# Relational layers: root product and bias moved into the PSUM accumulator, transposed inputs kept in SBUF, accumulator evacuation split over two engines

A Trainium2 kernel in raw Bass, reviewed for correctness before it was run.

## The reference

~~~python
import numpy as np
import jax
import jax.numpy as jnp
def _softmax(x, axis=-1):
    return jax.nn.softmax(x, axis=axis)
def _gelu(x):
    return jax.nn.gelu(x, approximate=True)
def _silu(x):
    return jax.nn.silu(x)
def _sigmoid(x):
    return jax.nn.sigmoid(x)
def _layernorm(x, axis=-1, eps=1e-05):
    m = jnp.mean(x, axis=axis, keepdims=True)
    v = jnp.var(x, axis=axis, keepdims=True)
    return (x - m) / jnp.sqrt(v + eps)
def _scatter_add(tgt, idx, src, axis=0):
    return tgt.at[idx].add(src)
def _segment_sum(src, seg, n):
    return jax.ops.segment_sum(src, seg, n)
kernel_name = 'mk_gnn_resnorm_d2_gnn_r32_40d893'
def setup_inputs(seed: int=0):
    np.random.seed(seed)
    _w = jnp.asarray
    def _rec_inputs():
        import jax
        import jax.numpy as jnp
        _gk = jax.random.key(seed)
        x = -0.0003713 + 1 * jax.random.normal(jax.random.fold_in(_gk, 1), (3125, 128), jnp.float32)
        src = jax.random.randint(jax.random.fold_in(_gk, 2), (100000,), 0, 3125, jnp.int32)
        dst = jnp.minimum((3125 * jax.random.uniform(jax.random.fold_in(_gk, 3), (100000,)) ** 2.0).astype(jnp.int32), 99999)
        _o = jnp.argsort(dst, stable=True)
        src = src[_o]
        dst = dst[_o]
        edge_attr_64 = -5.16925e-05 + 1.00005 * jax.random.normal(jax.random.fold_in(_gk, 11), (100000, 64), jnp.float32)
        edge_type_8 = jax.random.randint(jax.random.fold_in(_gk, 13), (100000,), 0, 8, jnp.int32)
        return (x, src, dst, edge_attr_64, edge_type_8)
    x, src, dst, edge_attr_64, edge_type_8 = _rec_inputs()
    def _L0_gnn_setup():
        import jax, jax.numpy as jnp
        import numpy as np
        N_NODES = 3125
        N_EDGES = 50000
        IN_CH = 128
        OUT_CH = 128
        EDGE_DIM = 64
        key = jax.random.key(seed)
        ks = jax.random.split(key, 7)
        x = jax.random.normal(ks[0], (N_NODES, IN_CH), dtype=jnp.float32)
        edge_index = jax.random.randint(ks[1], (2, N_EDGES), 0, N_NODES, dtype=jnp.int64)
        edge_attr = jax.random.normal(ks[2], (N_EDGES, EDGE_DIM), dtype=jnp.float32)
        lim1 = 1.0 / np.sqrt(IN_CH)
        W_lin = jax.random.uniform(ks[3], (IN_CH, OUT_CH), minval=-lim1, maxval=lim1, dtype=jnp.float32)
        b_lin = jax.random.uniform(ks[4], (OUT_CH,), minval=-lim1, maxval=lim1, dtype=jnp.float32)
        lim2 = 1.0 / np.sqrt(EDGE_DIM)
        W_edge = jax.random.uniform(ks[5], (EDGE_DIM, OUT_CH), minval=-lim2, maxval=lim2, dtype=jnp.float32)
        b_edge = jax.random.uniform(ks[6], (OUT_CH,), minval=-lim2, maxval=lim2, dtype=jnp.float32)
        return {'x': x, 'edge_index': edge_index, 'edge_attr': edge_attr, 'W_lin': W_lin, 'b_lin': b_lin, 'W_edge': W_edge, 'b_edge': b_edge}
    _L0_gnn_all = _L0_gnn_setup()
    _L0_gnn_in = {k: v for k, v in _L0_gnn_all.items() if k in ('W_lin', 'b_lin', 'W_edge', 'b_edge')}
    del _L0_gnn_all
    def _L1_gnn_setup():
        import jax, jax.numpy as jnp
        import numpy as np
        N = 3125
        E = 18750
        R = 8
        F = 128
        H = 128
        def rgcn_conv(x, src, dst, etype, W, root, bias):
            n, r = (x.shape[0], W.shape[0])
            msg = x[src]
            seg = dst * r + etype
            sums = jax.ops.segment_sum(msg, seg, num_segments=n * r)
            cnt = jax.ops.segment_sum(jnp.ones((src.shape[0],), dtype=x.dtype), seg, num_segments=n * r)
            h = (sums / jnp.maximum(cnt, 1.0)[:, None]).reshape(n, r, -1)
            return jnp.einsum('nrf,rfo->no', h, W) + x @ root + bias
        key = jax.random.key(seed)
        ks = jax.random.split(key, 12)
        s = 0.05
        x = jax.random.normal(ks[0], (N, F), dtype=jnp.float32)
        edge_index = jax.random.randint(ks[1], (2, E), 0, N, dtype=jnp.int64)
        edge_type = jnp.sort(jax.random.randint(ks[2], (E,), 0, R, dtype=jnp.int64))
        return {'x': x, 'edge_index': edge_index, 'edge_type': edge_type, 'W1': jax.random.normal(ks[3], (R, F, H), dtype=jnp.float32) * s, 'root1': jax.random.normal(ks[4], (F, H), dtype=jnp.float32) * s, 'b1': jax.random.normal(ks[5], (H,), dtype=jnp.float32) * s, 'W2': jax.random.normal(ks[6], (R, H, H), dtype=jnp.float32) * s, 'root2': jax.random.normal(ks[7], (H, H), dtype=jnp.float32) * s, 'b2': jax.random.normal(ks[8], (H,), dtype=jnp.float32) * s, 'W3': jax.random.normal(ks[9], (R, H, H), dtype=jnp.float32) * s, 'root3': jax.random.normal(ks[10], (H, H), dtype=jnp.float32) * s, 'b3': jax.random.normal(ks[11], (H,), dtype=jnp.float32) * s}
    _L1_gnn_all = _L1_gnn_setup()
    _L1_gnn_in = {k: v for k, v in _L1_gnn_all.items() if k in ('W1', 'root1', 'b1', 'W2', 'root2', 'b2', 'W3', 'root3', 'b3')}
    del _L1_gnn_all
    return {'x': x, 'src': src, 'dst': dst, 'edge_attr_64': edge_attr_64, 'edge_type_8': edge_type_8, 'L0_gnn_W_lin': _L0_gnn_in['W_lin'], 'L0_gnn_b_lin': _L0_gnn_in['b_lin'], 'L0_gnn_W_edge': _L0_gnn_in['W_edge'], 'L0_gnn_b_edge': _L0_gnn_in['b_edge'], 'L1_gnn_W1': _L1_gnn_in['W1'], 'L1_gnn_root1': _L1_gnn_in['root1'], 'L1_gnn_b1': _L1_gnn_in['b1'], 'L1_gnn_W2': _L1_gnn_in['W2'], 'L1_gnn_root2': _L1_gnn_in['root2'], 'L1_gnn_b2': _L1_gnn_in['b2'], 'L1_gnn_W3': _L1_gnn_in['W3'], 'L1_gnn_root3': _L1_gnn_in['root3'], 'L1_gnn_b3': _L1_gnn_in['b3']}
def reference(x, src, dst, edge_attr_64, edge_type_8, L0_gnn_W_lin, L0_gnn_b_lin, L0_gnn_W_edge, L0_gnn_b_edge, L1_gnn_W1, L1_gnn_root1, L1_gnn_b1, L1_gnn_W2, L1_gnn_root2, L1_gnn_b2, L1_gnn_W3, L1_gnn_root3, L1_gnn_b3):
    import jax
    import jax.numpy as jnp
    def _L0_gnn_ref(x, edge_index, edge_attr, W_lin, b_lin, W_edge, b_edge):
        import jax, jax.numpy as jnp
        import numpy as np
        N_NODES = 3125
        N_EDGES = 50000
        IN_CH = 128
        OUT_CH = 128
        EDGE_DIM = 64
        h = x @ W_lin + b_lin
        row, col = (edge_index[0], edge_index[1])
        x_j = h[col]
        msg = x_j + (edge_attr @ W_edge + b_edge)
        aggr = jax.ops.segment_sum(msg, row, num_segments=h.shape[0])
        return jax.nn.relu(aggr)
    def _L1_gnn_ref(x, edge_index, edge_type, W1, root1, b1, W2, root2, b2, W3, root3, b3):
        import jax, jax.numpy as jnp
        import numpy as np
        N = 3125
        E = 18750
        R = 8
        F = 128
        H = 128
        def rgcn_conv(x, src, dst, etype, W, root, bias):
            n, r = (x.shape[0], W.shape[0])
            msg = x[src]
            seg = dst * r + etype
            sums = jax.ops.segment_sum(msg, seg, num_segments=n * r)
            cnt = jax.ops.segment_sum(jnp.ones((src.shape[0],), dtype=x.dtype), seg, num_segments=n * r)
            h = (sums / jnp.maximum(cnt, 1.0)[:, None]).reshape(n, r, -1)
            return jnp.einsum('nrf,rfo->no', h, W) + x @ root + bias
        src, dst = (edge_index[0], edge_index[1])
        u = jax.nn.relu(rgcn_conv(x, src, dst, edge_type, W1, root1, b1))
        u = jax.nn.relu(rgcn_conv(u, src, dst, edge_type, W2, root2, b2))
        return rgcn_conv(u, src, dst, edge_type, W3, root3, b3)
    edge_index = jnp.stack([src, dst])
    x = _layernorm(x + _L0_gnn_ref(x, edge_index, edge_attr_64, L0_gnn_W_lin, L0_gnn_b_lin, L0_gnn_W_edge, L0_gnn_b_edge), axis=-1)
    x = _layernorm(x + _L1_gnn_ref(x, edge_index, edge_type_8, L1_gnn_W1, L1_gnn_root1, L1_gnn_b1, L1_gnn_W2, L1_gnn_root2, L1_gnn_b2, L1_gnn_W3, L1_gnn_root3, L1_gnn_b3), axis=-1)
    return x
_drawn_inputs = setup_inputs
def setup_inputs(seed=0):
    import zlib
    import numpy as np
    out = dict(_drawn_inputs(seed))
    spreads = {}
    factors = {}
    for name, (base, spread) in spreads.items():
        noise = np.random.default_rng([zlib.crc32(name.encode()), seed]).standard_normal(out[name].shape)
        drawn = base * np.exp(spread * noise) if base else spread * noise
        out[name] = jnp.asarray(drawn.astype(out[name].dtype))
    for name, factor in factors.items():
        out[name] = (out[name] * factor).astype(out[name].dtype)
    return out
~~~

## The kernel before

This version passed the check below.

Parts that the change does not touch are left out, as marked.

~~~python
from contextlib import ExitStack
import concourse.bass as bass
from concourse import mybir
F32 = mybir.dt.float32
F16 = mybir.dt.float16
I32 = mybir.dt.int32
ALU = mybir.AluOpType
ACT = mybir.ActivationFunctionType
AX = mybir.AxisListType
ET = mybir.EngineType
P = 128
D = 128
EA = 64
R = 8
EPS = 1e-5
CH = 8
CLAMPED = "a count of window starts at or before the tile, less one, cannot leave 0..NW-1"
def ds(start, size):
    return bass.ds(start, size)
def gnn_resnorm(nc, x, src, dst, edge_attr, edge_type, W_lin, b_lin, W_edge, b_edge, W1, root1, b1,
                W2, root2, b2, W3, root3, b3, out):
    N = x.shape[0]
    E = src.shape[0]
    NW = -(-N // P)
    LAST = N - (NW - 1) * P
    COLS = -(-E // (P * CH * 2)) * CH * 2
    FULL = E - (P - 1) * COLS
    EC = COLS // CH
    TC = -(-(E // P + NW) // CH)
    TILES = TC * CH
    HT = TILES // 2
    HC = COLS // 2
    SLOTS = TILES * P
    EA1 = EA + 1
    SUM = D + EA1
    META = 3
    ZB = 8
    SPARE = TILES - (E + P - 1) // P
    PAY = EA + META
    FREE = 4095
    FREE_WIN = FREE >> 7
    CB = 11
    NB = 4
    LEAD = 14
    PACE = COLS * NB // (EC - LEAD) // NB * NB
# ... lines 46 to 50 left out
    with ctx:
        def sb(name, shape, dt=F32):
            return ctx.enter_context(nc.sbuf_tensor(name, shape, dt))
        def sem(name):
            return ctx.enter_context(nc.semaphore(name))
        slot_rows = nc.dram_tensor("slot_rows", [SLOTS + NW * P + COLS, PAY], F32).ap()
        slot_blocks = slot_rows.rearrange("(b r) f -> b (r f)", r=P // ZB)
        y_table = [nc.dram_tensor(f"y_table{l}", [NW * P * R, D], F32).ap() for l in range(3)]
# ... lines 59 to 122 left out
        late_a = in_win[:, :].bitcast(F32)
        late_b = count_to[:, :].bitcast(F32)
        sel_f = late_a[:, 0:2048].rearrange("p (b k m) -> p b k m", b=2, k=CH)
        sel_sT = late_a[:, 2048:3072].rearrange("p (b m) -> p b m", b=2)
        sel_s = late_a[:, 3072:4096].bitcast(F16).rearrange("p (b k m) -> p b k m", b=2, k=CH)
        CS = CH * (D + PAY)
        slots = [late_a[:, 4096 + b * CS:4096 + (b + 1) * CS] for b in range(NB - 1)] + [last_slots[:, :]]
        slots = [s.rearrange("p (k f) -> p k f", k=CH) for s in slots]
        rows = late_a[:, 4096:6144].rearrange("p (b k f) -> p b k f", b=2, k=CH)
        h = late_a[:, 6144:6144 + NW * D]
        sort_h = late_a[:, 4096:4096 + NB * (4 * P + TILES + NW * R) // 2].bitcast(F16)
        cuts = [0]
        for width in (P, 2 * P, TILES, P, NW * R):
            cuts.append(cuts[-1] + NB * width)
        sel_lo, sel_lo_hi, sel_hi, sel_dst, sel_wt = (
            sort_h[:, a:z].rearrange("p (b m) -> p b m", b=NB) for a, z in zip(cuts, cuts[1:]))
        assert 4096 + (NB - 1) * CS <= 9344 and 4096 + cuts[-1] // 2 <= 9344
        sums = late_b[:, 0:NW * SUM]
        rooted = late_b[:, 0:NW * D]
        y_st = late_b[:, NW * D:NW * D + 2 * R * D].rearrange("p (b f) -> p b f", b=2)
        hT = late_b[:, NW * D + 2 * R * D:NW * D + 2 * R * D + 4 * P].rearrange("p (b f) -> p b f", b=2)
        nodes = late_b[:, 5760:5760 + NW * D]
        assert NW * D + 2 * R * D + 4 * P == 5760 and 5760 + NW * D <= NW * COLS // 2
        win_st = late_a[:, 9344:9344 + 2 * SUM].rearrange("p (b f) -> p b f", b=2)
        assert 6144 + NW * D == 9344 and 9344 + 2 * SUM <= NW * COLS // 2
        assert 2 * CH * P == 2048
        w_lin = sb("w_lin", [P, D])
        w_ea = sb("w_ea", [EA1, D])
        b_two = sb("b_two", [EA1, 2, D])
        WR = (R + 1) * D
        w_rel = [meta[:, 0:WR], meta[:, WR:2 * WR],
                 raw[:, :, :].rearrange("p a c -> p (a c)").bitcast(F32)[:, 0:WR]]
        bias = [sb(f"bias{l}", [P, D]) for l in range(3)]
        ps = ctx.enter_context(nc.psum_tensor("ps", [P, 8, 512], F32))
        ps_flat = ps[:, :, :].rearrange("p a b -> p (a b)")
        ACC = -(-NW * D // 512)
        TRN = [ps[:, 4 + half, 0:256].bitcast(F16) for half in range(2)]
        LOOK = ps[:, 6, 0:CH * R]
        assert ACC == 7 and 2 * SUM <= 512 and CH == 8
        names = ("tails_set iota_made zeros_made pool_const src_in dst_in type_in x_in w_in spare_cleared to_clear_made last_cleared "
                 "dve_step mask_made scan_made behind_made half_made rows_made counts_ready offsets_ready term_made term_added "
                 "start_turned started_made windows_made meta_made staged lo_picked codes_made "
                 "hi_picked sort_used slots_made slots_used idx_made sel_made picks_made turned "
                 "turned_copied pair_made tile_added looked looked_used w_step weighted "
                 "bias_made nodes_cleared chunk_begun n_staged h_staged n_turned n_copied n_made n_taken n_stat bn_step sd_made h_made h_turned "
                 "h_copied y_made y_taken_act y_taken_dve l_idx_made l_sel_made l_chunk_used "
                 "summed out_made out_in")
        S = {n: sem(n) for n in names.split()}
        ea_in_sem = [sem(f"ea_loaded{i}") for i in range(2)]
        scattered = [sem(f"scattered{i}") for i in range(NB)]
        slots_in = [sem(f"slots_in{i}") for i in range(NB)]
        gathered = [sem(f"gathered{i}") for i in range(NB)]
        l_gathered = [sem(f"l_gathered{i}") for i in range(2)]
        y_written = [sem(f"y_written{i}") for i in range(2)]
        NCONST = 8
        block = ctx.enter_context(nc.Block())
        def wait_used(eng, semaphore, value):
            if not (isinstance(value, int) and value == 0):
                eng.wait_ge(semaphore, value)
        def in_turns(eng, n, body, turns=2):
            for i in range(turns):
                body(i, i, 0)
            with eng.Fori(1, n // turns) as j:
                for b in range(turns):
                    body(turns * j + b, b, j)
            for i in range(n // turns * turns, n):
                body(i, i % turns, i // turns)
        def in_turns_ahead(eng, n, early, late, turns=2):
            early(0, 0, 0)
            for i in range(turns):
                early(i + 1, (i + 1) % turns, (i + 1) // turns)
                late(i, i, 0)
            with eng.Fori(1, n // turns) as j:
                for b in range(turns):
                    early(turns * j + b + 1, (b + 1) % turns, j + (b + 1) // turns)
# ... lines 198 to 200 left out
        def _(sp):
# ... lines 202 to 209 left out
            edges(2, edge_type, S["type_in"])
            attr_by_col = bass.AP(tensor=edge_attr.tensor, offset=edge_attr.offset,
                                  ap=[[COLS * EA, P], [1, COLS * EA]])
            def load_attr(i, par, parts):
# ... lines 214 to 220 left out
            sp.dma_start(slot_rows[SLOTS - SPARE * P:SLOTS, :].rearrange("(p i) f -> p (i f)", p=P).rearrange(
                "p (i f) -> p i f", f=SPARE * PAY // 2),
                zeros[:, 0:SPARE * PAY // 2].unsqueeze(1).to_broadcast([P, 2, SPARE * PAY // 2])
                ).then_inc(S["spare_cleared"], 16)
            with sp.Fori(1, FULL // CH // 2) as j:
                for par in range(2):
                    load_attr(2 * j + par, par, ((0, P),))
            with sp.Fori(FULL // CH // 2, EC // 2) as j:
                for par in range(2):
                    load_attr(2 * j + par, par, ((0, 112), (112, P - 1)))
            def load_x():
                sp.wait_ge(S["nodes_cleared"], 1)
                sp.dma_start(nodes[:, 0:(NW - 1) * D].rearrange("p (w f) -> p w f", f=D),
                             x[0:(NW - 1) * P, :].rearrange("(w p) f -> p w f", p=P)).then_inc(S["x_in"], 16)
                sp.dma_start(nodes[0:LAST, (NW - 1) * D:NW * D], x[(NW - 1) * P:N, :]).then_inc(S["x_in"], 16)
            def load_weights():
                sp.dma_start(w_lin[:, :], W_lin).then_inc(S["w_in"], 16)
                sp.dma_start(w_ea[0:EA, :], W_edge).then_inc(S["w_in"], 16)
                for i, b in enumerate((b_lin, b_edge)):
                    sp.dma_start(b_two[EA:EA1, i, :], b.rearrange("(a f) -> a f", a=1)).then_inc(S["w_in"], 16)
                for l, (W, root, b) in enumerate(((W1, root1, b1), (W2, root2, b2), (W3, root3, b3))):
                    sp.dma_start(w_rel[l][:, 0:R * D].rearrange("f (r o) -> f r o", r=R),
                                 W.rearrange("r f o -> f r o")).then_inc(S["w_in"], 16)
                    sp.dma_start(w_rel[l][:, R * D:(R + 1) * D], root).then_inc(S["w_in"], 16)
                    sp.dma_start(bias[l][:, :], b.rearrange("(a f) -> a f", a=1).to_broadcast([P, D])
                                 ).then_inc(S["w_in"], 16)
            load_x()
            for b in range(NB):
                sp.wait_ge(scattered[b], 16 * CH * -(-(EC - b) // NB))
            sp.wait_ge(S["sort_used"], COLS + NB)
            def load_slots(i, b, n):
                sp.wait_ge(S["slots_used"], i + 1)
                sp.dma_start(slots[b][:, :, D:D + PAY],
                             slot_chunks[ds(i, 1), :, :, :].squeeze(0)
                             ).then_inc(slots_in[b], 16)
                if isinstance(i, int) and i == NB - 1:
                    load_weights()
            in_turns(sp, TC, load_slots, NB)
            for l in range(3):
                def store_y(w, par, n):
                    sp.wait_ge(S["y_taken_act"], w + (l * NW + 3))
                    sp.wait_ge(S["y_taken_dve"], w + (l * NW + 3))
                    sp.dma_start(y_rows[l][ds(w * P, P), :], y_st[:, par, :]).then_inc(y_written[par], 16)
                in_turns(sp, NW, store_y)
            sp.wait_ge(S["out_made"], 1)
            sp.dma_start(out[0:(NW - 1) * P, :].rearrange("(w p) f -> p w f", p=P),
# ... lines 267 to 270 left out
        def _(pool):
            nc.gpsimd.memset(raw[:, :, FULL:COLS], FREE).then_inc(S["tails_set"], 1)
            nc.gpsimd.iota(iota[:, :], pattern=[[1, TILES]], base=0, channel_multiplier=0,
                           allow_small_or_imprecise_dtypes=True).then_inc(S["iota_made"], 1)
            nc.gpsimd.memset(zeros[:, :], 0.0).then_inc(S["zeros_made"], 1)
            nc.gpsimd.memset(ones[:, :], 1.0).then_inc(S["pool_const"], 1)
            nc.gpsimd.memset(meta[:, :], 1.0).then_inc(S["pool_const"], 1)
            nc.gpsimd.iota(iota_h[:, :], pattern=[[1, TILES]], base=0, channel_multiplier=0,
                           allow_small_or_imprecise_dtypes=True).then_inc(S["pool_const"], 1)
            nc.gpsimd.iota(iota1[:, :], pattern=[[1, P]], base=1, channel_multiplier=0,
                           allow_small_or_imprecise_dtypes=True).then_inc(S["pool_const"], 1)
            pool.wait_ge(S["pool_const"], 4)
            nc.gpsimd.affine_select(out=ident[:, :], in_=ones[:, :], compare_op=ALU.is_equal, fill=0.0, base=0,
                                    pattern=[[1, P]], channel_multiplier=-1).then_inc(S["pool_const"], 1)
            nc.gpsimd.affine_select(out=ident_h[:, :], in_=ones[:, :], compare_op=ALU.is_equal, fill=0.0,
                                    base=0, pattern=[[1, P]], channel_multiplier=-1
                                    ).then_inc(S["pool_const"], 1)
            nc.gpsimd.affine_select(out=before[:, :], in_=ones[:, :], compare_op=ALU.is_gt, fill=0.0, base=0,
                                    pattern=[[1, P]], channel_multiplier=-1).then_inc(S["pool_const"], 1)
            nc.gpsimd.memset(eps[:, :], EPS).then_inc(S["pool_const"], 1)
            pool.wait_ge(S["zeros_made"], 1)
            pool.wait_ge(S["spare_cleared"], 16)
            pool.wait_ge(S["to_clear_made"], 1)
            for k in range(ZB):
                nc.gpsimd.indirect_dma_start(
                    out=slot_blocks, out_offset=bass.IndirectOffsetOnAxis(ap=clear_idx[0:NW, k:k + 1], axis=0),
                    in_=zeros[0:NW, :], in_offset=None).then_inc(S["last_cleared"], 16)
            pool.wait_ge(S["last_cleared"], 16 * ZB)
            def scatter(i, b, n):
                pool.wait_ge(S["staged"], 3 * i + 9)
                pool.sem_inc(S["chunk_begun"], 1)
                for k in range(CH):
                    nc.gpsimd.indirect_dma_start(
                        out=slot_rows, out_offset=bass.IndirectOffsetOnAxis(ap=row_st[:, b, k:k + 1], axis=0),
                        in_=stage[:, b, PAY * k:PAY * (k + 1)], in_offset=None).then_inc(scattered[b], 16)
            in_turns(pool, EC, scatter, NB)
            def gather_x(i, b, n):
                pool.wait_ge(S["idx_made"], i + 1)
                pool.sem_inc(S["chunk_begun"], 1)
                for k in range(CH):
                    nc.gpsimd.indirect_dma_start(
                        out=slots[b][:, k, 0:D], out_offset=None, in_=x,
                        in_offset=bass.IndirectOffsetOnAxis(ap=idx_st[:, b, k:k + 1], axis=0)
                        ).then_inc(gathered[b], 16)
            in_turns(pool, TC, gather_x, NB)
            pool.wait_ge(S["tile_added"], TILES + CH)
            def stage_sums(w, par, n):
                pool.wait_ge(S["n_turned"], w + 1)
                nc.gpsimd.tensor_copy(win_st[:, par, :], sums[:, ds(w * SUM, SUM)]
                                      ).then_inc(S["n_staged"], 1)
            in_turns(pool, NW, stage_sums)
            for l in range(3):
                if l:
                    pool.wait_ge(S["h_made"], NW + ACC * l)
                def stage_h(w, par, n):
                    if l == 0:
                        pool.wait_ge(S["h_made"], w + 1)
                    pool.wait_ge(S["h_turned"], w + (l * NW + 1))
                    nc.gpsimd.tensor_copy(win_st[:, par, 0:D], (h if l else nodes)[:, ds(w * D, D)]
                                          ).then_inc(S["h_staged"], 1)
                in_turns(pool, NW, stage_h)
                pool.wait_ge(y_written[0], 16 * (NW // 2 + 1) * (l + 1))
                pool.wait_ge(y_written[1], 16 * (NW // 2) * (l + 1))
                def gather_y(i, par, n):
                    pool.wait_ge(S["l_idx_made"], i + (l * TC + 1))
                    pool.wait_ge(S["l_chunk_used"], i + (l * TC + 1))
                    pool.sem_inc(S["chunk_begun"], 1)
                    for k in range(CH):
                        nc.gpsimd.indirect_dma_start(
                            out=rows[:, par, k, :], out_offset=None, in_=y_table[l],
                            in_offset=bass.IndirectOffsetOnAxis(ap=idx_st[:, par, k:k + 1], axis=0)).then_inc(l_gathered[par], 16)
                in_turns(pool, TC, gather_y)
        @block.scalar
        def _(act):
            act.sem_inc(S["staged"], 6)
            act.sem_inc(S["y_taken_act"], 2)
            def copy(o, i, func=ACT.Copy, **kw):
                return nc.scalar.activation(o, i, func, **kw)
            def build_rows(i, par, loaded, b, n):
                act.wait_ge(ea_in_sem[par], 32 * loaded + 32)
                wait_used(act, scattered[b], 16 * CH * n)
                st = stage[:, b, :].rearrange("p (k f) -> p k f", f=PAY)
                copy(st[:, :, 0:EA], ea_in[:, par, :].rearrange("p (k f) -> p k f", f=EA)
                     ).then_inc(S["staged"], 1)
                if isinstance(i, int) and i == 0:
                    act.wait_ge(S["meta_made"], 1)
                copy(st[:, :, EA:PAY], meta[:, ds(i * CH * META, CH * META)].rearrange("p (k f) -> p k f", f=META)
                     ).then_inc(S["staged"], 1)
                if isinstance(i, int) and i == 0:
                    act.wait_ge(S["rows_made"], 1)
                copy(row_st[:, b, :], row_of[:, ds(i * CH, CH)]).then_inc(S["staged"], 1)
            def weigh_codes(c, b):
                act.wait_ge(S["lo_picked"], c + 1)
                for q, code in enumerate((code_hi, code_lo)):
                    ins = copy(sel_lo_hi[:, b, q * P:(q + 1) * P], sel_lo[:, b, :], scale=code[:, ds(c, 1)])
                ins.then_inc(S["codes_made"], 1)
            act.wait_ge(S["pool_const"], NCONST)
            copy(half_h[:, :], ident[:, :], scale=0.5).then_inc(S["half_made"], 1)
            for i in range(LEAD):
                build_rows(i, i % 2, i // 2, i % NB, i // NB)
            with act.Fori(0, (EC - LEAD) // NB) as j:
                for q in range(NB):
                    build_rows(j * NB + (LEAD + q), (LEAD + q) % 2, 2 * j + (LEAD + q) // 2,
                               (LEAD + q) % NB, j + (LEAD + q) // NB)
                    for k in range(PACE // NB * q, PACE // NB * (q + 1)):
                        weigh_codes(j * PACE + k, k % NB)
            with act.Fori((EC - LEAD) // NB * PACE // NB, COLS // NB) as j:
                for b in range(NB):
                    weigh_codes(NB * j + b, b)
            def make_idx(i, b, n):
                act.wait_ge(slots_in[b], 16 * n + 16)
                copy(idx_st[:, b, :], slots[b][:, :, D + EA + 2]).then_inc(S["idx_made"], 1)
            def copy_turned(i, b, n):
                for half in range(2):
                    act.wait_ge(S["turned"], 2 * i + half + 1)
                    act.wait_ge(S["looked"], 2 * i + half + 1)
                    copy(sel_sT[:, half, :], TRN[half]).then_inc(S["turned_copied"], 1)
            in_turns_ahead(act, TC, make_idx, copy_turned, NB)
            def copy_turned_sums(w, par, n):
                act.wait_ge(S["n_turned"], w + 3)
                act.wait_ge(S["n_made"], w + 1)
                copy(hT[:, par, 0:P], ps[:, par, 0:P])
                copy(hT[0:EA1, par, P:2 * P], ps[0:EA1, par, P:2 * P]).then_inc(S["n_copied"], 1)
            in_turns(act, NW, copy_turned_sums)
            def root_of_var(k):
                act.wait_ge(S["bn_step"], NW * (k + 1))
                nc.scalar.activation(rstd[:, :], mv[:, :].rearrange("p (w t) -> p w t", t=2)[:, :, 1],
                                     ACT.Sqrt, bias=eps[:, 0:1]).then_inc(S["sd_made"], 1)
            root_of_var(0)
            for l in range(3):
                def copy_hT(w, par, n):
                    act.wait_ge(S["h_turned"], w + (l * NW + 3))
                    act.wait_ge(S["y_made"], w + (l * NW + 1))
                    copy(hT[:, par, 0:P], ps[:, par, 0:P], ACT.Relu if l else ACT.Copy
                         ).then_inc(S["h_copied"], 1)
                def take_y(w, par, n):
                    act.wait_ge(S["y_made"], w + (l * NW + 3))
                    wait_used(act, y_written[par], 16 * n + 16 * l * (NW // 2 + 1 - par))
                    copy(y_st[:, par, 0:512], ps[:, 2 + 3 * par, :]).then_inc(S["y_taken_act"], 1)
                in_turns_ahead(act, NW, copy_hT, take_y)
                def edge_idx(i, par, n):
                    wait_used(act, l_gathered[par], 16 * CH * n + 16 * CH * l * (TC // 2 + 1 - par))
                    copy(idx_st[:, par, :], slot_row[:, ds(i * CH, CH)]).then_inc(S["l_idx_made"], 1)
                in_turns(act, TC, edge_idx)
            root_of_var(1)
        @block.tensor
        def _(pe):
            pe.sem_inc(S["slots_used"], NB)
            pe.sem_inc(S["sort_used"], NB)
            for name in ("term_added", "looked", "n_made", "l_chunk_used", "y_made",
                         "n_turned", "h_turned"):
                pe.sem_inc(S[name], 2)
            def clear(banks):
                for b in banks:
                    nc.tensor.matmul(ps[:, b, :], zeros[:, 0:P], zeros[:, 0:512],
                                     start=True, stop=False, skip_group_check=True)
            def add(o, a, b):
                return nc.tensor.matmul(o, a, b, start=False, stop=False, skip_group_check=True)
            def whole(o, a, b):
                return nc.tensor.matmul(o, a, b, start=True, stop=True, skip_group_check=True)
            def windows(k, i):
                _, w = nc.values_load_multi_w_load_instructions(
                    tile_win[0:1, k, ds(i * CH, CH)], engines=[ET.PE], min_val=0, max_val=NW - 1,
                    skip_runtime_bounds_check_because=CLAMPED)
                return w
            pe.wait_ge(S["pool_const"], NCONST)
# ... lines 437 to 439 left out
            for k in range(2):
                pe.wait_ge(S["counts_ready"], k + 1)
                whole(ps[:, 5, 0:NW], before[:, :], counts[:, :])
                whole(ps[:, 5, 256:256 + NW], ones[:, :], counts[:, :]).then_inc(S["offsets_ready"], 1)
                for q in range(2):
                    if k == 0:
                        pe.wait_ge(S["behind_made"], 1)
                        nc.tensor.matmul(ps[:, 6 + q, 0:HC], ident[:, :], behind[:, q * HC:(q + 1) * HC],
                                         start=True, stop=False, skip_group_check=True)
                    else:
                        nc.tensor.matmul(ps[:, 6 + q, 0:HC], zeros_h, in_win[:, q * HC:(q + 1) * HC],
                                         start=True, stop=False, skip_group_check=True)
                def add_terms(w, par, n):
                    pe.wait_ge(S["term_made"], w + (k * NW + 1))
                    for q in range(2):
                        at = ds(w * COLS + q * HC, HC)
                        for part in range(2):
                            add(ps[:, 6 + q, 0:HC], diag[:, par, part, :], in_win[:, at])
                        m = add(ps[:, 6 + q, 0:HC], half_h[:, :], count_to[:, at])
                    m.then_inc(S["term_added"], 1)
                in_turns(pe, NW, add_terms)
                nc.tensor.transpose(ps[0:NW, 5, 0:P], start_tile[:, k, :], ident[:, :]
                                    ).then_inc(S["start_turned"], 1)
                pe.wait_ge(S["started_made"], k + 1)
                for q in range(2):
                    m = whole(ps[:, 6 + q, 0:HT], ones[0:NW, :], started[:, q * HT:(q + 1) * HT])
                m.then_inc(S["windows_made"], 1)
            clear(range(5))
# ... lines 468 to 477 left out
            def general(i, b, n):
# ... lines 479 to 488 left out
                for k in range(CH):
                    if k % 2 == 0:
                        pe.wait_ge(S["tile_added"], i * CH + k + 2)
                    m = whole(ps[:, k // 2, SUM * (k % 2):SUM * (k % 2 + 1)], sel_f[:, b % 2, k, :],
                              slots[b][:, k, 0:SUM])
                    if k % 2:
                        m.then_inc(S["pair_made"], 1)
                wait_used(pe, S["looked_used"], i)
                for half in range(2):
                    pe.wait_ge(S["turned_copied"], 2 * i + half + 1)
                    for k in range(4 * half, 4 * half + 4):
                        m = whole(LOOK[:, R * k:R * (k + 1)], sel_sT[:, half, P * (k % 4):P * (k % 4 + 1)],
                                  inv_cnt[:, ds(w_dst[k] * R, R)])
                    m.then_inc(S["looked"], 1)
                pe.wait_ge(S["pair_made"], i * (CH // 2) + CH // 2)
                pe.sem_inc(S["slots_used"], 1)
            in_turns(pe, TC, general, NB)
            pe.wait_ge(S["bias_made"], 1)
            pe.wait_ge(S["w_in"], 16 * 13)
            def turn_sums(w, par, n):
                pe.wait_ge(S["n_staged"], w + 1)
                nc.tensor.transpose(ps[:, par, 0:P], win_st[:, par, 0:D], ident[:, :])
                nc.tensor.transpose(ps[0:EA1, par, P:2 * P], win_st[:, par, D:SUM], ident[:, :]
                                    ).then_inc(S["n_turned"], 1)
            def node_sums(w, par, n):
                pe.wait_ge(S["n_copied"], w + 1)
                pe.wait_ge(S["n_taken"], w + 1)
                nc.tensor.matmul(ps[:, 2 + par, 0:D], hT[:, par, 0:P], w_lin[:, :], start=True, stop=False)
                nc.tensor.matmul(ps[:, 2 + par, 0:D], hT[0:EA1, par, P:2 * P], w_ea[:, :], start=False,
                                 stop=True).then_inc(S["n_made"], 1)
            in_turns_ahead(pe, NW, turn_sums, node_sums)
            for l in range(3):
                def turn_h(w, par, n):
                    pe.wait_ge(S["h_staged"], w + (l * NW + 1))
                    nc.tensor.transpose(ps[:, par, 0:P], win_st[:, par, 0:D], ident[:, :]
                                        ).then_inc(S["h_turned"], 1)
                def make_y(w, par, n):
                    pe.wait_ge(S["h_copied"], w + (l * NW + 1))
                    pe.wait_ge(S["y_taken_act"], w + (l * NW + 1))
                    pe.wait_ge(S["y_taken_dve"], w + (l * NW + 1))
                    for q in range(3):
                        n_q = min(512, (R + 1) * D - 512 * q)
                        m = whole(ps[:, 2 + 3 * par + q, 0:n_q], hT[:, par, 0:P],
                                  w_rel[l][:, 512 * q:512 * q + n_q])
                    m.then_inc(S["y_made"], 1)
                in_turns_ahead(pe, NW, turn_h, make_y)
                pe.wait_ge(S["y_taken_act"], NW * (l + 1) + 2)
                pe.wait_ge(S["y_taken_dve"], NW * (l + 1) + 2)
                clear(range(ACC))
                def relational(i, par, n):
                    w = windows(1, i)
                    pe.wait_ge(S["l_sel_made"], i + (l * TC + 1))
                    pe.wait_ge(l_gathered[par], 16 * CH * n + 16 * CH * (l * (TC // 2 + 1 - par) + 1))
                    for k in range(CH):
                        m = add(ps_flat[:, ds(w[k] * D, D)], sel_f[:, par, k, :], rows[:, par, k, :])
                    m.then_inc(S["l_chunk_used"], 1)
                in_turns(pe, TC, relational)
        @block.vector
        def _(dve):
            dve.sem_inc(S["tile_added"], CH)
            dve.sem_inc(S["n_taken"], 2)
            dve.sem_inc(S["y_taken_dve"], 2)
            v = nc.vector
            steps = [0]
# ... lines 553 to 570 left out
            def rank(k, index, slot, between=None):
# ... lines 572 to 576 left out
                def scan(w):
                    at = ds(w * COLS, COLS)
                    dve.wait_ge(S["mask_made"], w + (k * NW + 1))
                    v.tensor_tensor_scan(count_to[:, at], in_win[:, at], in_win[:, at], 0.0, ALU.add, ALU.max
                                         ).then_inc(S["scan_made"], 1)
                mask(0)
# ... lines 583 to 657 left out
            then(v.memset(sums[:, :], 0.0))
            v.memset(nodes[:, (NW - 1) * D:NW * D], 0.0).then_inc(S["nodes_cleared"], 1)
            def pick(o, n, scalar):
                return v.tensor_scalar(o, iota_h[:, 0:n], scalar, None, ALU.is_equal)
# ... lines 662 to 697 left out
            def take_chunk(i, b, n):
# ... lines 699 to 709 left out
                v.tensor_tensor(t, iota[:, 0:R].unsqueeze(1).to_broadcast([P, CH, R]),
                                slot_type[:, ds(i * CH, CH)].unsqueeze(2).to_broadcast([P, CH, R]),
                                ALU.is_equal).then_inc(S["w_step"], 1)
                dve.wait_ge(S["w_step"], 2 * i + 1)
# ... lines 714 to 720 left out
                v.tensor_tensor(slot_w[:, ds(i * CH, CH)], w_sum[:, :], slot_used[:, ds(i * CH, CH)], ALU.mult
                                ).then_inc(S["weighted"], 1)
            in_turns_ahead(dve, TC, one_hots, take_chunk, NB)
            dve.wait_ge(S["w_in"], 16 * 13)
            v.tensor_tensor(w_ea[EA:EA1, :], b_two[EA:EA1, 0, :], b_two[EA:EA1, 1, :], ALU.add
                            ).then_inc(S["bias_made"], 1)
            dve.wait_ge(S["x_in"], 32)
            def add_node_sums(w, par, n):
                dve.wait_ge(S["n_made"], w + 3)
                at = nodes[:, ds(w * D, D)]
                v.scalar_tensor_tensor(at, ps[:, 2 + par, 0:D], 0.0, at, ALU.max, ALU.add
                                       ).then_inc(S["n_taken"], 1)
                dve.wait_ge(S["n_taken"], w + 3)
                v.bn_stats(stats[:, ds(w * 6, 6)], at).then_inc(S["n_stat"], 1)
            in_turns(dve, NW, add_node_sums)
            def norm(t, k, done):
                dve.wait_ge(S["n_stat"], NW * (k + 1))
                for w in range(NW):
                    v.bn_aggr(mv[:, 2 * w:2 * w + 2], stats[:, 6 * w:6 * w + 6]).then_inc(S["bn_step"], 1)
                dve.wait_ge(S["bn_step"], NW * (k + 1))
                dve.wait_ge(S["sd_made"], k + 1)
                then(v.reciprocal(rstd[:, :], rstd[:, :]))
                for w in range(NW):
                    at = t[:, w * D:(w + 1) * D]
                    m = v.tensor_scalar(at, at, mv[:, 2 * w:2 * w + 1], rstd[:, w:w + 1], ALU.subtract, ALU.mult)
                    if done is not None:
                        m.then_inc(done, 1)
                return m
            norm(nodes, 0, S["h_made"])
            for l in range(3):
                def take_y(w, par, n):
                    dve.wait_ge(S["y_made"], w + (l * NW + 3))
                    wait_used(dve, y_written[par], 16 * n + 16 * l * (NW // 2 + 1 - par))
                    v.tensor_copy(y_st[:, par, 512:1024], ps[:, 3 + 3 * par, :])
                    v.tensor_tensor(rooted[:, ds(w * D, D)], ps[:, 4 + 3 * par, 0:D], bias[l][:, :], ALU.add
                                    ).then_inc(S["y_taken_dve"], 1)
                in_turns(dve, NW, take_y)
                def weighted_one_hots(i, par, n):
                    dve.wait_ge(S["l_chunk_used"], i + (l * TC + 1))
                    for k in range(CH):
                        m = v.tensor_scalar(sel_f[:, par, k, :], iota[:, 0:P], slot_lo[:, ds(i * CH + k, 1)],
                                            slot_w[:, ds(i * CH + k, 1)], ALU.is_equal, ALU.mult)
                    m.then_inc(S["l_sel_made"], 1)
                in_turns(dve, TC, weighted_one_hots)
                dve.wait_ge(S["l_chunk_used"], TC * (l + 1) + 2)
                for b in range(ACC):
                    n = min(512, NW * D - 512 * b)
                    at = ds(512 * b, n)
                    v.tensor_tensor(h[:, at], ps[:, b, 0:n], rooted[:, at], ALU.add).then_inc(S["h_made"], 1)
            dve.wait_ge(S["h_made"], NW + 3 * ACC)
            then(v.tensor_tensor(h[:, :], h[:, :], nodes[:, :], ALU.add))
            for w in range(NW):
                v.bn_stats(stats[:, 6 * w:6 * w + 6], h[:, w * D:(w + 1) * D]).then_inc(S["n_stat"], 1)
            norm(h, 1, None).then_inc(S["out_made"], 1)
_INS = ["x", "src", "dst", "edge_attr_64", "edge_type_8", "L0_gnn_W_lin", "L0_gnn_b_lin", "L0_gnn_W_edge",
        "L0_gnn_b_edge", "L1_gnn_W1", "L1_gnn_root1", "L1_gnn_b1", "L1_gnn_W2", "L1_gnn_root2", "L1_gnn_b2",
        "L1_gnn_W3", "L1_gnn_root3", "L1_gnn_b3"]
def kernel(**inputs):
    import numpy as _np
    import concourse.bacc as _bacc
    from concourse import mybir as _mybir
    from concourse.bass_utils import run_bass_kernel_spmd as _run
    nc = _bacc.Bacc("TRN2", target_bir_lowering=False, num_devices=1)
    arrays, args = {}, []
    for name in _INS:
        a = _np.ascontiguousarray(inputs[name])
        arrays[f"in_{name}_dram"] = a
        args.append(nc.dram_tensor(f"in_{name}_dram", a.shape, _mybir.dt.from_np(a.dtype), kind="ExternalInput").ap())
    shape = inputs["x"].shape
    args.append(nc.dram_tensor("out_dram", shape, _mybir.dt.float32, kind="ExternalOutput").ap())
# ... lines 791 to 794 left out
~~~

## The change

The root product and the bias of each relational layer are accumulated in PSUM together with the relational messages, so VectorE no longer adds them through a separate SBUF buffer. ScalarE keeps every transposed node window in `kept_hT` and feeds it back through the two `hT` slots. TensorE opens each accumulator bank with a ones-times-bias matmul, then adds `hT.T @ root` per window. The first two layers are evacuated by VectorE (four banks) and ScalarE (three banks), and the last layer's evacuation adds `nodes` directly.

~~~diff
--- before.py
+++ after.py
@@ -137,9 +137,9 @@
         sel_lo, sel_lo_hi, sel_hi, sel_dst, sel_wt = (
             sort_h[:, a:z].rearrange("p (b m) -> p b m", b=NB) for a, z in zip(cuts, cuts[1:]))
         assert 4096 + (NB - 1) * CS <= 9344 and 4096 + cuts[-1] // 2 <= 9344
         sums = late_b[:, 0:NW * SUM]
-        rooted = late_b[:, 0:NW * D]
+        kept_hT = late_b[:, 0:NW * P]
         y_st = late_b[:, NW * D:NW * D + 2 * R * D].rearrange("p (b f) -> p b f", b=2)
         hT = late_b[:, NW * D + 2 * R * D:NW * D + 2 * R * D + 4 * P].rearrange("p (b f) -> p b f", b=2)
         nodes = late_b[:, 5760:5760 + NW * D]
         assert NW * D + 2 * R * D + 4 * P == 5760 and 5760 + NW * D <= NW * COLS // 2
@@ -151,22 +151,23 @@
         b_two = sb("b_two", [EA1, 2, D])
         WR = (R + 1) * D
         w_rel = [meta[:, 0:WR], meta[:, WR:2 * WR],
                  raw[:, :, :].rearrange("p a c -> p (a c)").bitcast(F32)[:, 0:WR]]
-        bias = [sb(f"bias{l}", [P, D]) for l in range(3)]
+        bias = [sb(f"bias{l}", [1, D]) for l in range(3)]
         ps = ctx.enter_context(nc.psum_tensor("ps", [P, 8, 512], F32))
         ps_flat = ps[:, :, :].rearrange("p a b -> p (a b)")
         ACC = -(-NW * D // 512)
+        DVE_BANKS = ACC // 2 + 1
         TRN = [ps[:, 4 + half, 0:256].bitcast(F16) for half in range(2)]
         LOOK = ps[:, 6, 0:CH * R]
         assert ACC == 7 and 2 * SUM <= 512 and CH == 8
         names = ("tails_set iota_made zeros_made pool_const src_in dst_in type_in x_in w_in spare_cleared to_clear_made last_cleared "
                  "dve_step mask_made scan_made behind_made half_made rows_made counts_ready offsets_ready term_made term_added "
                  "start_turned started_made windows_made meta_made staged lo_picked codes_made "
                  "hi_picked sort_used slots_made slots_used idx_made sel_made picks_made turned "
                  "turned_copied pair_made tile_added looked looked_used w_step weighted "
-                 "bias_made nodes_cleared chunk_begun n_staged h_staged n_turned n_copied n_made n_taken n_stat bn_step sd_made h_made h_turned "
-                 "h_copied y_made y_taken_act y_taken_dve l_idx_made l_sel_made l_chunk_used "
+                 "bias_made nodes_cleared chunk_begun n_staged h_staged n_turned n_copied n_made n_taken n_stat bn_step sd_made h_made h_made_act h_turned "
+                 "h_copied hT_kept root_staged root_added y_made y_taken_act y_taken_dve l_idx_made l_sel_made l_chunk_used "
                  "summed out_made out_in")
         S = {n: sem(n) for n in names.split()}
         ea_in_sem = [sem(f"ea_loaded{i}") for i in range(2)]
         scattered = [sem(f"scattered{i}") for i in range(NB)]
@@ -241,10 +242,9 @@
                 for l, (W, root, b) in enumerate(((W1, root1, b1), (W2, root2, b2), (W3, root3, b3))):
                     sp.dma_start(w_rel[l][:, 0:R * D].rearrange("f (r o) -> f r o", r=R),
                                  W.rearrange("r f o -> f r o")).then_inc(S["w_in"], 16)
                     sp.dma_start(w_rel[l][:, R * D:(R + 1) * D], root).then_inc(S["w_in"], 16)
-                    sp.dma_start(bias[l][:, :], b.rearrange("(a f) -> a f", a=1).to_broadcast([P, D])
-                                 ).then_inc(S["w_in"], 16)
+                    sp.dma_start(bias[l][:, :], b.rearrange("(a f) -> a f", a=1)).then_inc(S["w_in"], 16)
             load_x()
             for b in range(NB):
                 sp.wait_ge(scattered[b], 16 * CH * -(-(EC - b) // NB))
             sp.wait_ge(S["sort_used"], COLS + NB)
@@ -320,9 +320,10 @@
                                       ).then_inc(S["n_staged"], 1)
             in_turns(pool, NW, stage_sums)
             for l in range(3):
                 if l:
-                    pool.wait_ge(S["h_made"], NW + ACC * l)
+                    pool.wait_ge(S["h_made"], NW + DVE_BANKS * l)
+                    pool.wait_ge(S["h_made_act"], (ACC - DVE_BANKS) * l)
                 def stage_h(w, par, n):
                     if l == 0:
                         pool.wait_ge(S["h_made"], w + 1)
                     pool.wait_ge(S["h_turned"], w + (l * NW + 1))
@@ -402,24 +403,41 @@
                     act.wait_ge(S["h_turned"], w + (l * NW + 3))
                     act.wait_ge(S["y_made"], w + (l * NW + 1))
                     copy(hT[:, par, 0:P], ps[:, par, 0:P], ACT.Relu if l else ACT.Copy
                          ).then_inc(S["h_copied"], 1)
+                    act.wait_ge(S["h_copied"], w + (l * NW + 1))
+                    copy(kept_hT[:, ds(w * P, P)], hT[:, par, 0:P]).then_inc(S["hT_kept"], 1)
                 def take_y(w, par, n):
                     act.wait_ge(S["y_made"], w + (l * NW + 3))
                     wait_used(act, y_written[par], 16 * n + 16 * l * (NW // 2 + 1 - par))
-                    copy(y_st[:, par, 0:512], ps[:, 2 + 3 * par, :]).then_inc(S["y_taken_act"], 1)
+                    copy(y_st[:, par, 0:512], ps[:, 2 + 2 * par, :]).then_inc(S["y_taken_act"], 1)
                 in_turns_ahead(act, NW, copy_hT, take_y)
+                act.wait_ge(S["hT_kept"], NW * (l + 1))
+                def stage_hT(w, par, n):
+                    act.wait_ge(S["root_added"], w + (l * NW + 1))
+                    copy(hT[:, par, 0:P], kept_hT[:, ds(w * P, P)]).then_inc(S["root_staged"], 1)
                 def edge_idx(i, par, n):
                     wait_used(act, l_gathered[par], 16 * CH * n + 16 * CH * l * (TC // 2 + 1 - par))
                     copy(idx_st[:, par, :], slot_row[:, ds(i * CH, CH)]).then_inc(S["l_idx_made"], 1)
-                in_turns(act, TC, edge_idx)
+                for i in range(2):
+                    edge_idx(i, i, 0)
+                in_turns(act, NW, stage_hT)
+                with act.Fori(1, TC // 2) as j:
+                    for par in range(2):
+                        edge_idx(2 * j + par, par, j)
+                edge_idx(TC - 1, 0, TC // 2)
+                if l < 2:
+                    act.wait_ge(S["l_chunk_used"], TC * (l + 1) + 2)
+                    for b in range(DVE_BANKS, ACC):
+                        n = min(512, NW * D - 512 * b)
+                        copy(h[:, 512 * b:512 * b + n], ps[:, b, 0:n]).then_inc(S["h_made_act"], 1)
             root_of_var(1)
         @block.tensor
         def _(pe):
             pe.sem_inc(S["slots_used"], NB)
             pe.sem_inc(S["sort_used"], NB)
             for name in ("term_added", "looked", "n_made", "l_chunk_used", "y_made",
-                         "n_turned", "h_turned"):
+                         "n_turned", "h_turned", "root_added"):
                 pe.sem_inc(S[name], 2)
             def clear(banks):
                 for b in banks:
                     nc.tensor.matmul(ps[:, b, :], zeros[:, 0:P], zeros[:, 0:512],
@@ -525,17 +543,24 @@
                 def make_y(w, par, n):
                     pe.wait_ge(S["h_copied"], w + (l * NW + 1))
                     pe.wait_ge(S["y_taken_act"], w + (l * NW + 1))
                     pe.wait_ge(S["y_taken_dve"], w + (l * NW + 1))
-                    for q in range(3):
-                        n_q = min(512, (R + 1) * D - 512 * q)
-                        m = whole(ps[:, 2 + 3 * par + q, 0:n_q], hT[:, par, 0:P],
-                                  w_rel[l][:, 512 * q:512 * q + n_q])
+                    for q in range(2):
+                        m = whole(ps[:, 2 + 2 * par + q, :], hT[:, par, 0:P], w_rel[l][:, 512 * q:512 * (q + 1)])
                     m.then_inc(S["y_made"], 1)
                 in_turns_ahead(pe, NW, turn_h, make_y)
                 pe.wait_ge(S["y_taken_act"], NW * (l + 1) + 2)
                 pe.wait_ge(S["y_taken_dve"], NW * (l + 1) + 2)
-                clear(range(ACC))
+                for b in range(ACC):
+                    n = min(512, NW * D - 512 * b)
+                    nc.tensor.matmul(ps[:, b, 0:n], ones[0:1, :],
+                                     bias[l][:, :].unsqueeze(1).to_broadcast([1, n // D, D]),
+                                     start=True, stop=False, skip_group_check=True)
+                def add_root(w, par, n):
+                    pe.wait_ge(S["root_staged"], w + (l * NW + 1))
+                    add(ps_flat[:, ds(w * D, D)], hT[:, par, 0:P], w_rel[l][:, R * D:(R + 1) * D]
+                        ).then_inc(S["root_added"], 1)
+                in_turns(pe, NW, add_root)
                 def relational(i, par, n):
                     w = windows(1, i)
                     pe.wait_ge(S["l_sel_made"], i + (l * TC + 1))
                     pe.wait_ge(l_gathered[par], 16 * CH * n + 16 * CH * (l * (TC // 2 + 1 - par) + 1))
@@ -750,11 +775,9 @@
             for l in range(3):
                 def take_y(w, par, n):
                     dve.wait_ge(S["y_made"], w + (l * NW + 3))
                     wait_used(dve, y_written[par], 16 * n + 16 * l * (NW // 2 + 1 - par))
-                    v.tensor_copy(y_st[:, par, 512:1024], ps[:, 3 + 3 * par, :])
-                    v.tensor_tensor(rooted[:, ds(w * D, D)], ps[:, 4 + 3 * par, 0:D], bias[l][:, :], ALU.add
-                                    ).then_inc(S["y_taken_dve"], 1)
+                    v.tensor_copy(y_st[:, par, 512:1024], ps[:, 3 + 2 * par, :]).then_inc(S["y_taken_dve"], 1)
                 in_turns(dve, NW, take_y)
                 def weighted_one_hots(i, par, n):
                     dve.wait_ge(S["l_chunk_used"], i + (l * TC + 1))
                     for k in range(CH):
@@ -762,15 +785,19 @@
                                             slot_w[:, ds(i * CH + k, 1)], ALU.is_equal, ALU.mult)
                     m.then_inc(S["l_sel_made"], 1)
                 in_turns(dve, TC, weighted_one_hots)
                 dve.wait_ge(S["l_chunk_used"], TC * (l + 1) + 2)
-                for b in range(ACC):
-                    n = min(512, NW * D - 512 * b)
-                    at = ds(512 * b, n)
-                    v.tensor_tensor(h[:, at], ps[:, b, 0:n], rooted[:, at], ALU.add).then_inc(S["h_made"], 1)
-            dve.wait_ge(S["h_made"], NW + 3 * ACC)
-            then(v.tensor_tensor(h[:, :], h[:, :], nodes[:, :], ALU.add))
+                if l < 2:
+                    for b in range(DVE_BANKS):
+                        v.tensor_copy(h[:, 512 * b:512 * (b + 1)], ps[:, b, :]).then_inc(S["h_made"], 1)
+            made = NW + 2 * DVE_BANKS
+            for b in range(ACC):
+                n = min(512, NW * D - 512 * b)
+                at = ds(512 * b, n)
+                v.tensor_tensor(h[:, at], ps[:, b, 0:n], nodes[:, at], ALU.add).then_inc(S["h_made"], 1)
             for w in range(NW):
+                if w * D % 512 == 0:
+                    dve.wait_ge(S["h_made"], made + w * D // 512 + 1)
                 v.bn_stats(stats[:, 6 * w:6 * w + 6], h[:, w * D:(w + 1) * D]).then_inc(S["n_stat"], 1)
             norm(h, 1, None).then_inc(S["out_made"], 1)
 _INS = ["x", "src", "dst", "edge_attr_64", "edge_type_8", "L0_gnn_W_lin", "L0_gnn_b_lin", "L0_gnn_W_edge",
         "L0_gnn_b_edge", "L1_gnn_W1", "L1_gnn_root1", "L1_gnn_b1", "L1_gnn_W2", "L1_gnn_root2", "L1_gnn_b2",
~~~

## The check

The check is the build for the chip, then a run in the instruction-level simulator with its race detector on. The run must end, and the outputs must be finite and agree with the reference within bounds. The ways it can end:

A. it passes
B. a data race: two accesses to the same memory (SBUF, PSUM or DRAM) that nothing orders, a PSUM bank conflict among them
C. a semaphore race: a wait that different increments can meet, or an increment or clear that is not ordered with a wait and can change what the wait sees
D. deadlock or hang: instructions wait on each other for ever, whether the build finds the cycle, the simulator stops, or the run times out
E. NaN or inf turns up in an output or on the way
F. wrong values: finite, but they differ from the reference by more than the check allows
G. a read of memory that was never written or still holds another tile's data, or an access out of bounds
H. the build refuses the kernel: no space, an operand or instruction that the hardware rules do not allow, or a check of the builder such as low-precision accumulation
I. the chip stops the program with an error

## The review, before the run

Sizes: NW=25, COLS=784, EC=98, TC=101, ACC=7, DVE_BANKS=4.

**`hT`, two slots, now with two uses per layer.**
- `copy_hT(w)` overwrites a slot that `make_y(w-2)` and the new keep copy read. `y_made` starts at 2, so `w + (l*NW+1)` means `make_y(w-2)` is done.
- Keep copy w-2 precedes `copy_hT(w-1)` on ScalarE. That copy's completion is awaited by `act.wait_ge(S["h_copied"], ...)` before `copy_hT(w)` issues. The old code already lets a later increment on one engine cover earlier instructions (`copy_turned_sums`).
- `stage_hT(0)` and `stage_hT(1)` pass on the initial 2 of `root_added`. By then `take_y(24)` has waited for `y_made >= l*NW+27`, so every `make_y` has read its slot. `hT_kept >= NW*(l+1)` closes the keep copies.
- For later w, `root_added >= w+l*NW+1` means `add_root(w-2)` is done.
- The next layer's `copy_hT(0)` needs `h_turned`, which TensorE raises after all `add_root` work.

**`kept_hT`, columns 0..3199 of `late_b`.** It overlays `sums`, whose last reader is `stage_sums`. The first keep copy waits for a layer-0 `turn_h`. That depends on `stage_h`, `h_made`, and so on all the node sums. `y_st` starts at 3200 and `hT` at 5248, so neither overlaps it. Relu is applied in `copy_hT`, so the kept copy is the correct root input.

**PSUM.**
- Transposes use banks 0–1. `make_y` uses 2–3 or 4–5, with ScalarE reading 2 and 4 and VectorE 3 and 5.
- The bias matmuls on banks 0–6 follow both `y_taken` waits at `NW*(l+1)+2`. `make_y(24)` has already waited for the last `h_copied`.
- `start=True` sets the written bits on exactly the columns used. Bank 6 gets n=128, and only columns 0–127 are added to or read. `add_root` and `relational` then accumulate. Windows are 128 wide, so none crosses a bank.
- Evacuation waits for `l_chunk_used >= TC*(l+1)+2`. VectorE takes banks 0–3 and ScalarE takes 4–6.
- TensorE's next write depends on Pool's waits for `NW+4*l` and `3*l`, which match the increments.

**Counts.** ScalarE's split `edge_idx` covers 0–1, then 2..99 for j=1..49, then 100 with par 0 and n=50. That is 101 per layer, the same as `in_turns`. `root_staged`, `root_added` and `hT_kept` each advance 25 per layer. `w_in` still gets 13 transfers.

**Deadlock.** `edge_idx(0)` and `edge_idx(1)` come before the root loop, so gathers can begin. The root loop needs only TensorE past its `y_taken` waits, and both takers finish before then. TensorE runs `add_root` before `relational`, which fits ScalarE's order. For l=2 ScalarE skips evacuation and waits on `bn_step`, which VectorE supplies.

**Final layer.** `made` is 25+8=33. The seven adds raise `h_made` to 40, and the wait at w=24 is 33+6+1=40. Each `bn_stats` reads a bank slice already written. The old full-width add of `nodes` is folded in once. Each add has one PSUM input, which the Trainium skill's PSUM page allows VectorE.

**Shapes and numerics.** The `bias` tile is [1, 128], loaded by a plain [1, D] transfer. TensorE waits for all of `w_in` before any layer. Partial contraction already occurs with `ones[0:NW, :]`. The sum order changes only in fp32. Padding rows stay finite and are not stored.

**Least trust.** The bias matmul is the weakest point: `bias[l][:, :].unsqueeze(1).to_broadcast([1, n // D, D])` is a three-dimensional, zero-step moving operand against a two-dimensional output. The element counts agree (4*128=512, 1*128=128), and a repeated read is an ordinary access pattern. A builder that compares dimension by dimension would refuse it.

It also relies on `ones` still holding fp32 ones late in the kernel, and its declaration is not shown. The names support fp32, because some half-precision tiles (`iota_h`, `ident_h`) carry `_h`. No line shown overwrites it.

Chances: A 82%, B 5%, C 1%, D 2%, E 1%, F 3%, G 1%, H 5%, I 0%.

Forecast: A

## The result

The version passed the check.

## Which parts matter

Each of these was run through the same check:

- the change without its part at lines 245 to 406 (from `sp.dma_start(bias[l][:, :], b.rearrange("(a f) -> a f", a=1).to_broadc`) of the kernel before: was refused by the build ("AssertionError: in_.size() = 16384, out.size() = 128 in_.shape = (128, 128), out.shape = (1, 128) /   line 259, in _: in_turns(sp, TC, load_slots, NB) /   line 185, in in_turns: body(i, i, 0)")
- the change without its part at lines 409 to 414 (from `copy(y_st[:, par, 0:512], ps[:, 2 + 3 * par, :]).then_inc(S["y_taken_a`) of the kernel before: failed with a data race ("PsumBankConflict: PSUM bank conflict (core 0): Activation READ(ps) and the earlier DVE READ(ps) both use PSUM bank 5, partitions 0-31, and nothing orders them: the earlier instruction is DVE instruction #5181 and engine Activation is only synchronized with DVE instructions through #5157. Two engines may not access one 2048-byte PSUM bank within the same 32-partition quadrant at the same time, reads included and whether or not their bytes overlap (here partitions 0-127 on DVE and 0-127 on Activation): the bank is one single-ported RAM per partition and th")

## Why

The version passed, so the build accepted it, the race detector found nothing unordered and the values agreed.

**PSUM banks of `make_y`.** Two banks per parity replace three, so three places must agree.
- TensorE writes `ps[:, 2 + 2 * par + q, :]`, ScalarE reads `ps[:, 2 + 2 * par, :]` and VectorE reads `ps[:, 3 + 2 * par, :]`. ScalarE owns banks 2 and 4, VectorE 3 and 5.
- For one window, no wait orders ScalarE's `take_y` and VectorE's `take_y` against each other, so there disjoint banks are the only protection.
- The run without the part at lines 409 to 414 shows this. That part also held `stage_hT`, the split `edge_idx` and ScalarE's evacuation, but the reported error is at the banks. ScalarE kept `2 + 3 * par`, which is bank 5 for parity 1, where VectorE also reads. The tool reported "both use PSUM bank 5, partitions 0-31, and nothing orders them".

**Bias tile and its load.** The tile shrank to `sb(f"bias{l}", [1, D])`, so the load had to lose `.to_broadcast([P, D])`. Without that part the build refused it: "in_.size() = 16384, out.size() = 128".

**Accumulator.** Each of the seven banks gets one `start=True` matmul, the bias; `add_root` and `relational` only add.
- Bank 6 uses n = 3200 - 3072 = 128 columns, the same columns that are later added to and read.
- A second `start=True` for the root would overwrite the bias in its own window and clear the written bits of the whole bank, which four windows share in banks 0 to 5, so the next matmul onto each of the other windows would overwrite what is there instead of adding (not run). The Trainium skill's page "PSUM — Partial Sum Buffer" gives the bank-wide rule.
- The bias matmuls follow both `y_taken` waits at `NW * (l + 1) + 2`, so banks 2 to 5 are drained. `make_y` for w = 24 has already waited for the last `h_copied`, so banks 0 and 1 are drained too.

**`hT`, two slots, used twice per layer.**
- `take_y` at w = 24 waits for `y_made` at l*25 + 27, which is the initial 2 plus every `make_y` so far. Only then does ScalarE reach `stage_hT`.
- `act.wait_ge(S["hT_kept"], NW * (l + 1))` ensures that all keep copies have landed before `kept_hT` is read back.
- `root_added` starts at 2, so `stage_hT(w)` needs `add_root(w-2)` done. A start value of 3 would let ScalarE overwrite a slot being read (not run).

**`kept_hT` over three layers.** The next layer's first keep copy follows a wait on `h_turned`. TensorE raises that only after all `add_root` work, which needed every `root_staged`. The old contents have been read by then.

**Split evacuation.** In each of the first two layers VectorE raises `h_made` four times and ScalarE raises `h_made_act` three times.
- Pool waits for `NW + DVE_BANKS * l` and `(ACC - DVE_BANKS) * l`: 29 and 3, then 33 and 6.
- The second wait puts Pool directly behind ScalarE's writes of windows 16 to 24. Without it an order would still follow by a longer chain: from w = 4 on, `stage_h` needs an `h_turned` that TensorE raises after a `make_y` waiting for `h_copied`, and ScalarE raises that value only after its evacuation (not run).
- In the last layer `h_made` goes from 33 to 40, and the wait at w = 24 asks for 33 + 6 + 1 = 40.

**Gather trips.** The hand-split `edge_idx` covers 0 and 1, then 2 to 99, then `edge_idx(TC - 1, 0, TC // 2)`: 101 trips, with the right parity and count for trip 100.

**Not settled.** Both reduced runs stopped at their first error. They therefore do not show that the `hT_kept` wait, the Pool waits or the order of `stage_hT` and `edge_idx` are each needed. That they suffice here rests on the counts and on the full version's pass; neither shows that each is needed.

## On a chip

The bias matmul streams a moving operand with a repeated (zero-step) middle dimension, `bias[l][:, :].unsqueeze(1).to_broadcast([1, n // D, D])`; the build and simulator accept it, but nothing shown measures that form on a chip. The accumulator does not depend on bits left by an earlier kernel, since each bank opens with `start=True`; this rests on the code and on the Trainium skill's page "PSUM — Partial Sum Buffer".

## The review in hindsight

The forecast was right. The deciding steps were the bank count, "ScalarE reading 2 and 4 and VectorE 3 and 5", and the semaphore counts for `hT`, `edge_idx` and `h_made`. The first is exactly what the run without lines 409 to 414 confirmed.

The place it trusted least, the zero-step moving operand, was accepted by the build. Naming it with matching element counts (4*128 = 512, 1*128 = 128) was sound.

Two reuses were not worked out explicitly. One is `kept_hT` being overwritten in the next layer after `stage_hT` has read it. The other is bank 6, which held `LOOK` before layer 0. The first is closed by `h_turned`. For the second, the ScalarE block, shown in full, does not read `LOOK`, and any VectorE read of it comes before VectorE's `take_y`; the bias matmuls wait for `y_taken_dve`, and the race detector raised nothing.

## What to carry to other kernels

When PSUM banks are renumbered, list the bank that every engine touches for each parity: here one reader left on the old formula put two engines on bank 5 and the run failed the check, though both only read. When a tile shrinks, change its load in the same edit, since the build compares sizes. When a product moves into an accumulator, give each bank a single opening `start=True` matmul, let everything after it only add, and check that every column read has been written. When a reduction or evacuation is split over two engines, recount each engine's increments against every wait on the result.
